# A change to a kernel

A Trainium2 kernel in Tile for eight cores. Each change is traced through the code before it is run; then its result is given, and at the end why.

## The inputs

From the reference program:

~~~python
kernel_name = 'mk_flamingo_gated_d1_seqx_r4_7771a1'
~~~

The reference program's inputs, by name, type and shape, before any split over the cores:

~~~text
x: bfloat16 [4, 1024, 256]
ctx_1024: bfloat16 [4, 154, 256]
g_xattn: bfloat16 [1]
g_ffn: bfloat16 [1]
L0_xattn_Wq: bfloat16 [256, 256]
L0_xattn_bq: bfloat16 [256]
L0_xattn_Wk: bfloat16 [256, 256]
L0_xattn_bk: bfloat16 [256]
L0_xattn_Wv: bfloat16 [256, 256]
L0_xattn_bv: bfloat16 [256]
L0_xattn_Wo: bfloat16 [256, 256]
L0_xattn_bo: bfloat16 [256]
L0_ffn_w_fc: bfloat16 [1024, 256]
L0_ffn_b_fc: bfloat16 [1024]
L0_ffn_w_proj: bfloat16 [256, 1024]
L0_ffn_b_proj: bfloat16 [256]
~~~

## The kernel

This version passes the check below.

~~~python
import contextlib
import ml_dtypes
import numpy as np
import concourse.bass as bass
import concourse.tile as tile
from concourse import mybir
from concourse.libnrt import PhysicalAddress, get_dma_mask_from_physical, logical_to_physical_core_id
ALL = ("core_a", "core_b", "hbm")
AB = ("core_a", "core_b")
GROUPS = [list(range(8))]
BF = mybir.dt.bfloat16
F32 = mybir.dt.float32
U16 = mybir.dt.uint16
U32 = mybir.dt.uint32
AF = mybir.ActivationFunctionType
OP = mybir.AluOpType
AX = mybir.AxisListType
B, S, D, H = 4, 1024, 256, 16
NK = 154
QR = NK // 2
NM = (S - NK) // 2
M0 = 128 - QR
FF = 1024
NEG = -1e10
TINY = float(2.0 ** -126)
ORDER = """
qb0 qb1 vPe W5 qk0:h x12 qb2 qk1:f x13 zs rd0 x11 qk4:h rd1 ze qk2:h rd4 zb kq0_1:h rd2 kq0_0:h bn1 ex0_1 bn3
qk5:h ag1 qk3:h ex0_0 ag3 vv1 d1:POOL rd5 vv3 bn2 kq12_0:f rd3 rs1 kq12_1:h ex12_0 xr1 kq6_0:h rs3 ex12_1 xm1
xc1 ag2 kq6_1:h d3:DVE d2:POOL ex6_0 xa1 xr3 xt1 ex6_1 xm3 xv1:DVE tgl W4 av0 vv2 xr2 rs2 xc3 xa3 av1 ri0 F1_1
ob0 xm2 ri1 ob1 ot0 F1_0 G1_1 aT0 xc2 xa2 wp0 R1_1 G1_0 ot1 xt3 aT1 e1_1 xv3:ACT R1_0 W2 wp1 xt2 F3_0 x10
xv2:ACT e1_0 c1_1 bn0 F3_1 A1_1:POOL G3_0 c1_0 ag0 vv0 d0:DVE F2_0 R3_0 G3_1 rs0 xr0 T1_1 A1_0:POOL G2_0 F2_1
xm0 e3_0 xc0 V1_1:ACT R3_1 T1_0 xa0 G2_1 c3_0 R2_0 V1_0:ACT W2 xt0 A3_0:POOL xv0:ACT W3 S1_0 e2_0 R2_1 F0_0
c2_0 e3_1 e2_1 A2_0:DVE F0_1 G0_0 c2_1 c3_1 A2_1:DVE A3_1:POOL T3_0 G0_1 R0_0 T2_0 S1_1 V3_0:ACT e0_0 V2_0:ACT
c0_0 R0_1 T3_1 A0_0:POOL S3_0 V3_1:ACT e0_1 O1 T2_1 c0_1 S3_1 A0_1:DVE V2_1:ACT T0_0 O3 T0_1 V0_0:ACT S2_0
V0_1:DVE S2_1 S0_0 O2 S0_1 O0
"""
SENT = (1, 3, 2, 0)
def input_shard_spec():
    return {
        "x": (AB, None, None),
        "ctx_1024": (AB, None, None),
        "L0_ffn_w_fc": (ALL, None),
        "L0_ffn_w_proj": (None, ALL),
    }
def _consts():
    eye = np.eye(128, dtype=np.float32)
    z = np.zeros((128, 120), np.float32)
    z[np.arange(128), 56 + np.arange(128) // 16] = 1.0
    toe = np.zeros((128, NK + QR), np.float32)
    u = np.arange(NK + QR)[None, :]
    q = np.arange(128)[:, None]
    toe[(u - QR) > q] = NEG
    return eye, z, toe
def kernel(tc: tile.TileContext, ins: dict, outs: list) -> None:
    nc = tc.nc
    out = outs[0]
    eye, z, toe = _consts()
    c0 = nc.inline_tensor(np.concatenate([eye, z], 1).astype(ml_dtypes.bfloat16), name="c_eye_z")
    c1 = nc.inline_tensor(toe[:QR].astype(ml_dtypes.bfloat16), name="c_toe")
    es = contextlib.ExitStack()
    with es:
        es.enter_context(tc.manual_schedule(engines={
            mybir.EngineType.PE, mybir.EngineType.DVE, mybir.EngineType.Activation, mybir.EngineType.Pool}))
        sb = es.enter_context(tc.sbuf_pool(name="sb", bufs=1))
        wk = es.enter_context(tc.sbuf_pool(name="wk", bufs=4))
        ph = es.enter_context(tc.psum_pool(name="ph", bufs=3))
        pt = es.enter_context(tc.psum_pool(name="pt", bufs=2))
        px = es.enter_context(tc.psum_pool(name="px", bufs=1))
        pf = es.enter_context(tc.psum_pool(name="pf", bufs=2))
        def hbank():
            return ph.tile([128, 512], F32, name="hbank", tag="hbank")
        def tbank():
            return pt.tile([128, 1024], BF, name="tbank", tag="tbank")
        def fbank():
            return pf.tile([128, 512], F32, name="fbank", tag="fbank")
        ones = sb.tile([128, 128], BF, name="ones")
        nc.vector.memset(ones[:], 1.0)
        mhalf = sb.tile([128, 4], F32, name="mhalf")
        nc.vector.memset(mhalf[:], -0.5)
        fb = px.tile([128, 128], F32, name="fillb", tag="fillb")
        def fill(lhsT, rhs, n):
            for _ in range(n):
                nc.tensor.matmul(fb[0:lhsT.shape[1], 0:rhs.shape[1]], lhsT=lhsT, rhs=rhs, start=True, stop=True)
        pid_sp = nc.sync.partition_id()
        par_sp = pid_sp % 2
        ctx = sb.tile([QR, 2, D], BF, name="ctx")
        nc.scalar.dma_start(out=ctx[:], in_=ins["ctx_1024"][0].rearrange("(t p) d -> p t d", p=QR))
        wsh = sb.tile([128, 512], BF, name="wsh")
        nc.scalar.dma_start(out=wsh[:, 0:256], in_=ins["L0_ffn_w_fc"][:, :])
        nc.scalar.dma_start(out=wsh[:, 256:512].rearrange("p (h k) -> p h k", h=2),
                            in_=ins["L0_ffn_w_proj"][:, :].rearrange("(h p) k -> p h k", p=128))
        def wload(name, eng):
            t = sb.tile([128, 2, D], BF, name="w_" + name)
            eng.dma_start(out=t[:], in_=ins[name][:, :].rearrange("(t p) n -> p t n", p=128))
            return t
        xt = sb.tile([128, 4, D], BF, name="xt")
        xin = ins["x"][0]
        nc.sync.dma_start(out=xt[0:QR, 0, :], in_=xin[bass.ds(par_sp * QR + 2 * NM, QR), :])
        nc.sync.dma_start(out=xt[QR:128, 0, :], in_=xin[bass.ds(par_sp * NM, M0), :])
        cz = sb.tile([128, 248], BF, name="cz")
        nc.scalar.dma_start(out=cz[:], in_=c0[:])
        wkk = wload("L0_xattn_Wk", nc.scalar)
        wo = wload("L0_xattn_Wo", nc.scalar)
        wq = wload("L0_xattn_Wq", nc.sync)
        nc.sync.dma_start(out=xt[:, 1:4, :],
                          in_=xin[bass.ds(par_sp * NM + M0, 384), :].rearrange("(p t) d -> p t d", t=3))
        maskb = sb.tile([QR, NK], BF, name="maskb")
        nc.sync.dma_start(out=maskb[:], in_=c1[:, bass.ds(QR - par_sp * QR, NK)])
        warm = sb.tile([128, 1], F32, name="warm")
        nc.scalar.activation(out=warm[:], in_=mhalf[:, 0:1], func=AF.Tanh)
        g2 = sb.tile([128, 2], BF, name="g2")
        brow = sb.tile([1, 4, D], BF, name="brow")
        auxG = sb.tile([128, 8, 384], BF, name="auxG")
        auxP = sb.tile([128, D], BF, name="auxP")
        nc.vector.memset(auxG[:, :, 0:128], 0.0)
        nc.vector.memset(auxP[:], 0.0)
        nc.gpsimd.dma_start(out=brow[:, 2, :], in_=ins["L0_xattn_bv"][:].unsqueeze(0))
        wv = wload("L0_xattn_Wv", nc.gpsimd)
        for i, n in ((1, "L0_xattn_bk"), (0, "L0_xattn_bq"), (3, "L0_xattn_bo")):
            nc.gpsimd.dma_start(out=brow[:, i, :], in_=ins[n][:].unsqueeze(0))
        nc.gpsimd.dma_start(out=g2[:, 0:1], in_=ins["g_xattn"][:].unsqueeze(0).to_broadcast([128, 1]))
        nc.sync.dma_start(out=g2[:, 1:2], in_=ins["g_ffn"][:].unsqueeze(0).to_broadcast([128, 1]))
        nc.sync.dma_start(out=auxG[16:17, :, 0:128], in_=ins["L0_ffn_b_fc"][:].unsqueeze(0).rearrange("o (r n) -> o r n", r=8))
        nc.sync.dma_start(out=auxP[64:65, :], in_=ins["L0_ffn_b_proj"][:].unsqueeze(0))
        ident = cz[:, 0:128]
        def Z(c, n):
            return cz[:, 128 + 56 - c:128 + 56 - c + n]
        txa = sb.tile([128, 4, 384], BF, name="txa")
        cha = sb.tile([128, 4, 128], BF, name="cha")
        nc.vector.memset(txa[:, :, 256:384], 0.0)
        nc.vector.memset(txa[:, :, 272:273], 1.0)
        nc.vector.memset(cha[:], 0.0)
        nc.vector.memset(cha[:, :, 64:65], 1.0)
        tx = [txa[:, t, :] for t in range(4)]
        ch = [cha[:, t, :] for t in range(4)]
        fill(ones[:], ones[:], 19)
        tg = sb.tile([128, 2], F32, name="tg")
        vP = sb.tile([QR, 2, H, 17], BF, name="vP")
        nc.vector.memset(vP[:, :, :, 16:17], 1.0)
        ds = [sb.tile([128, D], F32, name="d%d" % t) for t in range(4)]
        onek = sb.tile([1, NK], BF, name="onek")
        nc.vector.memset(onek[:], 1.0)
        x1 = sb.tile([128, 4, D], F32, name="x1")
        mv = sb.tile([128, 5, 2], F32, name="mv")
        st = sb.tile([128, 5, 6], F32, name="st")
        ve = sb.tile([128, 5, 2], F32, name="ve")
        rs = sb.tile([128, 5, 2], F32, name="rs")
        sq = sb.tile([128, 2], F32, name="sq")
        nc.vector.memset(sq[:, 0:1], 1.0)
        nc.vector.memset(sq[:, 1:2], 1.0 / 256)
        nmu = sb.tile([128, 1], F32, name="nmu")
        def bn(i):
            nc.vector.bn_stats(out=st[:, i, :], in_=x1[:, i, :])
        def ag(i):
            nc.vector.bn_aggr(out=mv[:, i, :], in_=st[:, i, :])
        def vv(i):
            nc.vector.scalar_tensor_tensor(out=ve[:, i, :], in0=mv[:, i, 1:2].to_broadcast([128, 2]), scalar=1e-5,
                                           in1=sq[:], op0=OP.add, op1=OP.mult)
        def rstd(i):
            nc.gpsimd.tensor_tensor(out=rs[:, i, :], in0=ve[:, i, :], in1=mhalf[:, 0:2], op=OP.pow)
        csp = fbank()
        for kk in range(2):
            for t in range(2):
                nc.tensor.matmul(csp[:, kk:kk + 1], lhsT=ctx[:, t, 128 * kk:128 * kk + 128],
                                 rhs=ones[0:QR, 0:1], start=(t == 0), stop=(t == 1))
        cmT = sb.tile([128, 2], BF, name="cmT")
        nc.vector.tensor_scalar(out=cmT[:], in0=csp[:, 0:2], scalar1=1.0 / NK, scalar2=None, op0=OP.mult)
        fill(ones[:], ones[:], 18)
        ctxTp = tbank()
        for kk in range(2):
            for t in range(2):
                nc.tensor.transpose(ctxTp[:, 256 * kk + 128 * t:256 * kk + 128 * t + QR],
                                    ctx[:, t, 128 * kk:128 * kk + 128], ident[0:QR, 0:QR])
        ctxT = sb.tile([128, 2, NK], BF, name="ctxT")
        nc.scalar.copy(out=ctxT[:].rearrange("p k (t j) -> p k t j", t=2),
                       in_=ctxTp[:, 0:512].rearrange("p (k t j) -> p k t j", k=2, t=2)[:, :, :, 0:QR])
        vmp = fbank()
        for m in range(2):
            nc.tensor.matmul(vmp[:, m:m + 1], lhsT=brow[:, 2, 128 * m:128 * m + 128], rhs=ones[0:1, 0:1],
                             start=True, stop=False)
            for kk in range(2):
                nc.tensor.matmul(vmp[:, m:m + 1], lhsT=wv[:, kk, 128 * m:128 * m + 128], rhs=cmT[:, kk:kk + 1],
                                 start=False, stop=(kk == 1))
        wam = sb.tile([128, 16], BF, name="wam")
        w3 = wsh[:].rearrange("p (b k) -> p b k", k=32)
        wc = sb.tile([128, 16], BF, name="wc")
        we = sb.tile([128, 16], BF, name="we")
        wt = sb.tile([128, 512], BF, name="wt")
        wt3 = wt[:].rearrange("p (b k) -> p b k", k=32)
        wqz = sb.tile([128, 512], BF, name="wqz")
        xn = sb.tile([128, D], BF, name="xn")
        vmB = sb.tile([128, 2, 128], BF, name="vmB")
        nc.vector.tensor_reduce(out=wam[:], in_=w3, axis=AX.X, op=OP.max, apply_absolute_value=True)
        nc.vector.bn_stats(out=st[:, 4, :], in_=xt[:, 0, :])
        nc.vector.tensor_scalar(out=we[:].bitcast(U16), in0=wam[:].bitcast(U16), scalar1=0x7F80,
                                scalar2=None, op0=OP.bitwise_and)
        nc.vector.bn_aggr(out=mv[:, 4, :], in_=st[:, 4, :])
        nc.vector.tensor_scalar(out=wc[:], in0=we[:], scalar1=TINY, scalar2=24.0, op0=OP.max, op1=OP.mult)
        vv(4)
        wcb = wc[:].unsqueeze(2).to_broadcast([128, 16, 32])
        nc.vector.tensor_tensor(out=wt3, in0=w3, in1=wcb, op=OP.add)
        rstd(4)
        nc.vector.scalar_tensor_tensor(out=nmu[:], in0=mv[:, 4, 0:1], scalar=-1.0, in1=rs[:, 4, 0:1],
                                       op0=OP.mult, op1=OP.mult)
        nc.scalar.activation(out=xn[:], in_=xt[:, 0, :], func=AF.Identity, scale=rs[:, 4, 0:1], bias=nmu[:])
        nc.vector.tensor_copy(out=vmB[:], in_=vmp[:, 0:2].unsqueeze(2).to_broadcast([128, 2, 128]))
        nc.vector.tensor_tensor(out=wqz[:].rearrange("p (b k) -> p b k", k=32), in0=wt3, in1=wcb, op=OP.subtract)
        nc.scalar.activation(out=tg[:, 0:1], in_=g2[:, 0:1], func=AF.Tanh)
        vp = hbank()
        for t in range(2):
            nc.tensor.matmul(vp[0:QR, D * t:D * t + D], lhsT=ones[0:1, 0:QR], rhs=brow[:, 2, :],
                             start=(t == 0), stop=False)
        for t in range(2):
            for kk in range(2):
                nc.tensor.matmul(vp[0:QR, D * t:D * t + D], lhsT=ctxT[:, kk, QR * t:QR * t + QR],
                                 rhs=wv[:, kk, :], start=False, stop=(t + kk == 2))
        kp = fbank()
        for m in range(2):
            nc.tensor.matmul(kp[:, m * NK:m * NK + NK], lhsT=brow[:, 1, 128 * m:128 * m + 128],
                             rhs=onek[:], start=(m == 0), stop=False)
        for m in range(2):
            for kk in range(2):
                nc.tensor.matmul(kp[:, m * NK:m * NK + NK], lhsT=wkk[:, kk, 128 * m:128 * m + 128],
                                 rhs=ctxT[:, kk, :], start=False, stop=(m + kk == 2))
        kT = sb.tile([128, 2, NK], BF, name="kT")
        nc.scalar.copy(out=kT[:].rearrange("p m j -> p (m j)"), in_=kp[:, 0:2 * NK])
        cp = fbank()
        nc.tensor.matmul(cp[:, 0:256], lhsT=ones[0:1, 0:128], rhs=brow[:, 3, :], start=True, stop=False)
        qp = hbank()
        for m in range(2):
            nc.tensor.matmul(qp[:, m * QR:m * QR + QR], lhsT=brow[:, 0, 128 * m:128 * m + 128],
                             rhs=ones[0:1, 0:QR], start=(m == 0), stop=False)
        for kk in range(2):
            nc.tensor.matmul(cp[:, 0:256], lhsT=vmB[:, kk, :], rhs=wo[:, kk, :], start=False, stop=(kk == 1))
        xnTp = tbank()
        for kk in range(2):
            nc.tensor.transpose(xnTp[:, 128 * kk:128 * kk + QR], xn[0:QR, 128 * kk:128 * kk + 128],
                                ident[0:QR, 0:QR])
        xnT = sb.tile([128, 2, QR], BF, name="xnT")
        nc.scalar.copy(out=xnT[:], in_=xnTp[:, 0:256].rearrange("p (k j) -> p k j", k=2)[:, :, 0:QR])
        ctg = sb.tile([128, D], F32, name="ctg")
        nc.scalar.activation(out=ctg[:], in_=cp[:, 0:256], func=AF.Copy, scale=tg[:, 0:1])
        fill(ones[:], ones[:], 2)
        wtp = tbank()
        for i in range(4):
            nc.tensor.transpose(wtp[:, 128 * i:128 * i + 128], wqz[:, 128 * i:128 * i + 128], ident)
        wsend = sb.tile([128, 512], BF, name="wsend")
        nc.scalar.copy(out=wsend[:], in_=wtp[:, 0:512])
        wall = sb.tile([128, 8, 512], BF, name="wall")
        rv = [sb.tile([128, 8, D], BF, name="rv%d" % t) for t in range(4)]
        cc = es.enter_context(tc.collective(replica_groups=GROUPS, shared_outs=[wall[:], auxG[:]] + [r[:] for r in rv], sems=6))
        inc = cc.remote_dma_broadcast_einops(wall[:], wsend[:], remote_sem=cc.sems[4], repeat="R p f -> S p R f")
        cc.wait_inc(cc.sems[4], inc, acquire=[wall[:]])
        for m in range(2):
            for kk in range(2):
                nc.tensor.matmul(qp[:, m * QR:m * QR + QR], lhsT=wq[:, kk, 128 * m:128 * m + 128],
                                 rhs=xnT[:, kk, :], start=False, stop=(m + kk == 2))
        qbd = sb.tile([128, 2, 8, QR], BF, name="qbd")
        def qblock(i):
            m, a, b_ = ((0, 0, 3), (0, 3, 8), (1, 0, 8))[i]
            nc.vector.tensor_tensor(
                out=qbd[:, m, a:b_],
                in0=qp[:, m * QR:m * QR + QR].unsqueeze(1).to_broadcast([128, b_ - a, QR]),
                in1=Z(0, 8)[:, a:b_].unsqueeze(2).to_broadcast([128, b_ - a, QR]), op=OP.mult)
        xqs = [sb.tile([128, 3, 128], BF, name="xq%d" % t) for t in range(4)]
        def expo(out_, amax):
            nc.vector.tensor_scalar(out=out_.bitcast(U32), in0=amax.bitcast(U32), scalar1=0x7F800000,
                                    scalar2=None, op0=OP.bitwise_and)
        def shift(out_, e, n):
            nc.vector.tensor_scalar(out=out_, in0=e.unsqueeze(2).to_broadcast([128, n, 2]),
                                    scalar1=TINY, scalar2=24.0, op0=OP.max, op1=OP.mult)
        amx = [sb.tile([128, 8], F32, name="amx%d" % t) for t in range(4)]
        ebx = [sb.tile([128, 8], F32, name="ebx%d" % t) for t in range(4)]
        def center(t, eng):
            eng.tensor_scalar(out=ds[t][:], in0=x1[:, t, :], scalar1=mv[:, t, 0:1], scalar2=None, op0=OP.subtract)
        def xred(t):
            nc.vector.tensor_reduce(out=amx[t][:], in_=ds[t][:].rearrange("p (b k) -> p b k", k=32),
                                    axis=AX.X, op=OP.max, apply_absolute_value=True)
        def xm(t):
            nc.vector.tensor_scalar(out=ebx[t][:], in0=amx[t][:], scalar1=rs[:, t, 1:2], scalar2=16 * TINY,
                                    op0=OP.mult, op1=OP.max)
        def xc(t):
            hi = ebx[t][:].bitcast(U16).rearrange("p (b h) -> p b h", h=2)[:, :, 1:2]
            nc.vector.tensor_scalar(out=tx[t][:, 256:272].bitcast(U16).rearrange("p (b h) -> p b h", h=2),
                                    in0=hi.to_broadcast([128, 8, 2]), scalar1=0x7F80, scalar2=0x0040,
                                    op0=OP.bitwise_and, op1=OP.bitwise_or)
        def xa(t):
            c3 = tx[t][:, 256:272].rearrange("p (b h) -> p b h", h=2)
            nc.vector.scalar_tensor_tensor(out=tx[t][:, 0:256].rearrange("p (b k) -> p b k", k=32),
                                           in0=ds[t][:].rearrange("p (b k) -> p b k", k=32), scalar=rs[:, t, 0:1],
                                           in1=c3[:, :, 0:1].to_broadcast([128, 8, 32]), op0=OP.mult, op1=OP.add)
        xps = {}
        def copy(eng, out_, in_):
            if eng == "ACT":
                nc.scalar.copy(out=out_, in_=in_)
            else:
                nc.vector.tensor_copy(out=out_, in_=in_)
        def xtr(t):
            xp = xps[t] = tbank()
            for kk in range(3):
                nc.tensor.transpose(xp[:, 128 * kk:128 * kk + 128], tx[t][:, 128 * kk:128 * kk + 128], ident)
        def xv(t, eng):
            copy(eng, xqs[t][:].rearrange("p a b -> p (a b)"), xps[t][:, 0:384])
        negm = sb.tile([QR, H], BF, name="negm")
        pT = sb.tile([QR, 2, H, QR], BF, name="pT")
        rds = {}
        def qk(g, bank):
            lp = bank()
            hs = list(range(3 * g, min(3 * g + 3, H)))
            n = len(hs)
            reg = lp[0:QR, 0:n * NK].rearrange("p (h k) -> p h k", k=NK)
            rds[g] = (reg, hs[0], n)
            nc.tensor.matmul(reg, lhsT=ident[0:QR, 0:QR],
                             rhs=maskb[:].unsqueeze(1).to_broadcast([QR, n, NK]), start=True, stop=False)
            for i, h in enumerate(hs):
                nc.tensor.matmul(lp[0:QR, i * NK:(i + 1) * NK], lhsT=qbd[:, h // 8, h % 8, :],
                                 rhs=kT[:, h // 8, :], start=False, stop=(i == n - 1))
        def rd(g):
            reg, h0, n = rds[g]
            nc.vector.tensor_reduce(out=negm[:, h0:h0 + n], in_=reg, axis=AX.X, op=OP.max, negate=True)
        lts = {}
        def kq(h0, n, t, bank):
            lt = lts[h0, t] = bank()
            reg = lt[0:QR, 0:n * QR].rearrange("p (h k) -> p h k", k=QR)
            nc.tensor.matmul(reg, lhsT=maskb[:, QR * t:QR * t + QR],
                             rhs=ident[0:QR, 0:QR].unsqueeze(1).to_broadcast([QR, n, QR]),
                             start=True, stop=False)
            for a, b_ in ((h0, min(8, h0 + n)), (max(8, h0), h0 + n)):
                if a < b_:
                    nc.tensor.matmul(lt[0:QR, (a - h0) * QR:(b_ - h0) * QR],
                                     lhsT=kT[:, a // 8, QR * t:QR * t + QR],
                                     rhs=qbd[:, a // 8, a % 8:a % 8 + b_ - a, :], start=False, stop=False)
            for i in range(n):
                nc.tensor.matmul(lt[0:QR, i * QR:(i + 1) * QR],
                                 lhsT=negm[:, h0 + i:h0 + i + 1].to_broadcast([QR, QR]),
                                 rhs=ident[0:QR, 0:QR], start=False, stop=(i == n - 1))
        def ex(h0, n, t):
            nc.scalar.activation(out=pT[:, t, h0:h0 + n, :].rearrange("p h q -> p (h q)"),
                                 in_=lts[h0, t][0:QR, 0:n * QR], func=AF.Exp, scale=0.25)
        zsend = sb.tile([16, 384], BF, name="zsend")
        zz = {}
        def zsum():
            sp = zz["b"] = fbank()
            for kk in range(2):
                nc.tensor.matmul(sp[0:16, 0:128], lhsT=Z(8 * kk, 16), rhs=wsend[:, 128 * kk:128 * kk + 128],
                                 start=(kk == 0), stop=(kk == 1))
            nc.tensor.matmul(sp[0:16, 128:384], lhsT=Z(0, 16), rhs=wsend[:, 256:512], start=True, stop=True)
        def zev():
            nc.scalar.activation(out=zsend[:], in_=zz["b"][0:16, 0:384], func=AF.Copy, scale=-1.0)
        def zbc():
            inc = cc.remote_dma_broadcast_einops(auxG[0:16, :, :], zsend[:], remote_sem=cc.sems[5],
                                                 repeat="R p f -> S p R f")
            cc.wait_inc(cc.sems[5], inc, acquire=[auxG[0:16, :, :]])
            for r in range(8):
                nc.sync.dma_start(out=auxP[8 * r:8 * r + 8, :], in_=auxG[0:8, r, 128:384])
        aT = sb.tile([128, 2, 128], BF, name="aT")
        nc.gpsimd.tensor_copy(out=aT[:, :, QR:128], in_=vmB[:, :, QR:128])
        att = {}
        rinv = sb.tile([QR, H], F32, name="rinv")
        ob = sb.tile([QR, H, 16], BF, name="ob")
        obf = ob[:].rearrange("p h d -> p (h d)")
        PARTS = ((0, 12), (12, 16))
        def av(i):
            if i == 0:
                att["op"] = fbank()
            op_ = att["op"]
            for h in range(*PARTS[i]):
                for t in range(2):
                    nc.tensor.matmul(op_[0:QR, 17 * h:17 * h + 17], lhsT=pT[:, t, h, :], rhs=vP[:, t, h, :],
                                     start=(t == 0), stop=(t == 1))
        def op3(i):
            a, b_ = PARTS[i]
            return att["op"][0:QR, 17 * a:17 * b_].rearrange("p (h d) -> p h d", d=17)
        def ri(i):
            a, b_ = PARTS[i]
            nc.vector.reciprocal(out=rinv[:, a:b_], in_=op3(i)[:, :, 16])
        def obm(i):
            a, b_ = PARTS[i]
            nc.vector.tensor_tensor(out=ob[:, a:b_], in0=op3(i)[:, :, 0:16],
                                    in1=rinv[:, a:b_].unsqueeze(2).to_broadcast([QR, b_ - a, 16]), op=OP.mult)
        def otr(kk):
            oTp = att["oT", kk] = tbank()
            nc.tensor.transpose(oTp[:, 0:QR], obf[:, 128 * kk:128 * kk + 128], ident[0:QR, 0:QR])
        def aTc(kk):
            nc.vector.tensor_copy(out=aT[:, kk, 0:QR], in_=att["oT", kk][:, 0:QR])
        def wom(kk):
            if kk == 0:
                att["wo"] = fbank()
                nc.tensor.matmul(att["wo"][:, 0:256], lhsT=ones[0:1, 0:128], rhs=brow[:, 3, :], start=True, stop=False)
            nc.tensor.matmul(att["wo"][:, 0:256], lhsT=aT[:, kk, :], rhs=wo[:, kk, :], start=False, stop=(kk == 1))
        def gate(t, src):
            nc.vector.scalar_tensor_tensor(out=x1[:, t, :], in0=src[:, 0:256], scalar=tg[:, 0:1], in1=xt[:, t, :],
                                           op0=OP.mult, op1=OP.add)
        def plus(t):
            nc.gpsimd.tensor_tensor(out=x1[:, t, :], in0=xt[:, t, :], in1=ctg[:], op=OP.add)
        def vPe():
            nc.scalar.copy(out=vP[:, :, :, 0:16], in_=vp[0:QR, :].rearrange("p (t h d) -> p t h d", t=2, d=16))
        def tgl():
            nc.scalar.activation(out=tg[:, 1:2], in_=g2[:, 1:2], func=AF.Tanh)
            nc.scalar.activation(out=warm[:], in_=mhalf[:, 0:1], func=AF.Gelu)
        hfs = [sb.tile([128, 2, 512], F32, name="hf%d" % t) for t in range(4)]
        ths = [sb.tile([128, 2, 512], BF, name="th%d" % t) for t in range(4)]
        hqs = [sb.tile([128, 9, 128], BF, name="hq%d" % t) for t in range(4)]
        hps = {}
        def fc1(t, half):
            xq = xqs[t]
            hp = hps[t, half] = hbank()
            for kk in range(2):
                nc.tensor.matmul(hp[:], lhsT=xq[:, kk, :],
                                 rhs=wall[:, 4 * half:4 * half + 4, 128 * kk:128 * kk + 128],
                                 start=(kk == 0), stop=False)
            nc.tensor.matmul(hp[:], lhsT=xq[:, 2, :], rhs=auxG[:, 4 * half:4 * half + 4, 0:128],
                             start=False, stop=True)
        def gelu(t, half):
            nc.scalar.activation(out=hfs[t][:, half, :], in_=hps[t, half][:], func=AF.Gelu)
        amh = [sb.tile([128, 2, 16], F32, name="amh%d" % t) for t in range(4)]
        def hred(t, half):
            nc.vector.tensor_reduce(out=amh[t][:, half, :], in_=hfs[t][:, half, :].rearrange("p (b k) -> p b k", k=32),
                                    axis=AX.X, op=OP.max, apply_absolute_value=True)
        ebh = [sb.tile([128, 2, 16], F32, name="ebh%d" % t) for t in range(4)]
        def he(t, half):
            expo(ebh[t][:, half, :], amh[t][:, half, :])
        def hc(t, half):
            shift(ch[t][:, 32 * half:32 * half + 32].rearrange("p (b h) -> p b h", h=2), ebh[t][:, half, :], 16)
        def hadd(t, half, eng):
            cb = ch[t][:, 32 * half:32 * half + 32].rearrange("p (b h) -> p b h", h=2)[:, :, 0:1]
            eng.tensor_tensor(out=ths[t][:, half, :].rearrange("p (b k) -> p b k", k=32),
                              in0=hfs[t][:, half, :].rearrange("p (b k) -> p b k", k=32),
                              in1=cb.to_broadcast([128, 16, 32]), op=OP.add)
        tps = {}
        def htr(t, half):
            tp = tps[t, half] = tbank()
            for j in range(4):
                nc.tensor.transpose(tp[:, 128 * j:128 * j + 128], ths[t][:, half, 128 * j:128 * j + 128], ident)
            if half:
                nc.tensor.transpose(tp[:, 512:640], ch[t], ident)
        def hv(t, half, eng):
            n = 640 if half else 512
            copy(eng, hqs[t][:].rearrange("p a b -> p (a b)")[:, 512 * half:512 * half + n],
                 tps[t, half][:, 0:n])
        fps = {}
        def fc2(t, half):
            hq = hqs[t]
            if half == 0:
                fps[t] = fbank()
            fp = fps[t]
            for j in range(4 * half, 4 * half + 4):
                nc.tensor.matmul(fp[:, 0:256], lhsT=hq[:, j, :], rhs=wall[:, j, 256:512],
                                 start=(j == 0), stop=False)
            if half:
                nc.tensor.matmul(fp[:, 0:256], lhsT=hq[:, 8, :], rhs=auxP[:], start=False, stop=True)
        obs = [sb.tile([128, D], BF, name="ob%d" % t) for t in range(4)]
        def final(t):
            nc.vector.scalar_tensor_tensor(out=obs[t][:], in0=fps[t][:, 0:256], scalar=tg[:, 1:2], in1=x1[:, t, :],
                                           op0=OP.mult, op1=OP.add)
        def receivers():
            for arm in tc.SwitchCoreId([mybir.EngineType.Pool], n=512):
                rank = arm.logical % 8
                phys = [logical_to_physical_core_id(arm.logical - rank + r, arm.node_id_4, trn_type="TRN2")
                        for r in range(8)]
                assert phys[rank] == arm.pa.phys, (phys, arm)
                dst = PhysicalAddress.from_phys(phys[0])
                masks = [get_dma_mask_from_physical(p, phys[0]) for p in phys]
                for i, t in enumerate(SENT):
                    cc.remote_dma(rv[t][:, rank, :], obs[t][:], remote_sem=cc.sems[i], pid=dst.pnc,
                                  routing_id=arm.pa.rid, dma_engine_mask=masks[rank])
                if rank == 0:
                    for i, t in enumerate(SENT):
                        cc.wait_inc(cc.sems[i], sum(m.bit_count() for m in masks), acquire=[rv[t][:]])
        def store(t):
            r4 = rv[t][:].rearrange("q (b p) d -> q p b d", p=2)
            om = out[:, 0:2 * NM, :].rearrange("b (p r) d -> r p b d", p=2)
            oa = out[:, 2 * NM:S, :].rearrange("b (p r) d -> r p b d", p=2)
            for p in range(2):
                if t == 0:
                    nc.sync.dma_start(out=oa[:, p], in_=r4[0:QR, p])
                    nc.sync.dma_start(out=om[0:M0, p], in_=r4[QR:128, p])
                else:
                    nc.sync.dma_start(out=om[M0:NM, p].rearrange("(q t) b d -> t q b d", t=3)[t - 1], in_=r4[:, p])
        tasks = {"vPe": vPe, "tgl": tgl, "x10": lambda: gate(0, att["wo"]),
                 "zs": zsum, "ze": zev, "zb": zbc}
        def task(name, eng):
            if name in tasks:
                return tasks[name]()
            veng = nc.gpsimd if eng == "POOL" else nc.vector
            kind, rest = name[:2], name[2:]
            if kind in ("kq", "ex"):
                h0, t = (int(v) for v in rest.split("_"))
                n = min(6, H - h0)
                return kq(h0, n, t, fbank if eng == "f" else hbank) if kind == "kq" else ex(h0, n, t)
            if kind == "qk":
                return qk(int(rest), fbank if eng == "f" else hbank)
            if kind == "xv":
                return xv(int(rest), eng)
            simple = {"qb": qblock, "rd": rd, "bn": bn, "ag": ag, "vv": vv, "rs": rstd, "xr": xred, "xm": xm,
                      "xc": xc, "xa": xa, "xt": xtr, "x1": plus, "av": av, "ri": ri, "ob": obm,
                      "ot": otr, "aT": aTc, "wp": wom}
            if kind in simple:
                return simple[kind](int(rest))
            c, rest = name[0], name[1:]
            if c == "d":
                return center(int(rest), veng)
            if c == "O":
                return final(int(rest))
            if c == "W":
                return fill(ones[:], ones[:], int(rest))
            t, h = (int(v) for v in rest.split("_"))
            if c == "A":
                return hadd(t, h, veng)
            if c == "V":
                return hv(t, h, eng)
            return {"F": fc1, "G": gelu, "R": hred, "e": he, "c": hc, "T": htr, "S": fc2}[c](t, h)
        for item in ORDER.split():
            name, _, eng = item.partition(":")
            task(name, eng)
        receivers()
        with tc.If(pid_sp == 0):
            for t in SENT:
                store(t)
~~~

## The check

Each version is built for the chip and then run in the instruction-level simulator with its race detector on. The run must end, and the outputs must be finite and agree with the reference within bounds. A version can fail by a data race, a semaphore race, a deadlock, NaN or inf, wrong values, a read of memory that it has not written, or a refusal by the build. The simulator fills memory that was never written with NaN and refuses most reads of bytes that still belong to an earlier tile. Tile gives a tile its slot at its first write; tiles of one tag take their slots in the order in which the code first writes them, while other ready work may be reordered; a deadlock over slots is found when the kernel is built. The race detector takes semaphore waits and drains, with what follows from them, as order. Queue order serves between TensorE's matmuls and transposes, except in the row-tile case below; on another engine it does not order a compute instruction's write after an earlier compute instruction's read, whatever the distance. It also counts as data races, when nothing orders them, two engines on one PSUM bank and 32-partition quadrant, reads included; two matmuls from different row tiles of one tiling mode into one bank and quadrant; and two Pool instructions in which different Q7 cores both read or both write the same 16 partitions, the cores being counted from each operand's start partition. A wait on an engine's compute instruction covers its earlier compute instructions. Most reads of SBUF or PSUM bytes last written under another tensor's name are refused, padding included.

## Change 1, to the kernel above

~~~diff
--- before.py
+++ after.py
@@ -24,17 +24,17 @@
 NEG = -1e10
 TINY = float(2.0 ** -126)
 ORDER = """
-qb0 qb1 vPe W5 qk0:h x12 qb2 qk1:f x13 zs rd0 x11 qk4:h rd1 ze qk2:h rd4 zb kq0_1:h rd2 kq0_0:h bn1 ex0_1 bn3
-qk5:h ag1 qk3:h ex0_0 ag3 vv1 d1:POOL rd5 vv3 bn2 kq12_0:f rd3 rs1 kq12_1:h ex12_0 xr1 kq6_0:h rs3 ex12_1 xm1
-xc1 ag2 kq6_1:h d3:DVE d2:POOL ex6_0 xa1 xr3 xt1 ex6_1 xm3 xv1:DVE tgl W4 av0 vv2 xr2 rs2 xc3 xa3 av1 ri0 F1_1
-ob0 xm2 ri1 ob1 ot0 F1_0 G1_1 aT0 xc2 xa2 wp0 R1_1 G1_0 ot1 xt3 aT1 e1_1 xv3:ACT R1_0 W2 wp1 xt2 F3_0 x10
-xv2:ACT e1_0 c1_1 bn0 F3_1 A1_1:POOL G3_0 c1_0 ag0 vv0 d0:DVE F2_0 R3_0 G3_1 rs0 xr0 T1_1 A1_0:POOL G2_0 F2_1
-xm0 e3_0 xc0 V1_1:ACT R3_1 T1_0 xa0 G2_1 c3_0 R2_0 V1_0:ACT W2 xt0 A3_0:POOL xv0:ACT W3 S1_0 e2_0 R2_1 F0_0
-c2_0 e3_1 e2_1 A2_0:DVE F0_1 G0_0 c2_1 c3_1 A2_1:DVE A3_1:POOL T3_0 G0_1 R0_0 T2_0 S1_1 V3_0:ACT e0_0 V2_0:ACT
-c0_0 R0_1 T3_1 A0_0:POOL S3_0 V3_1:ACT e0_1 O1 T2_1 c0_1 S3_1 A0_1:DVE V2_1:ACT T0_0 O3 T0_1 V0_0:ACT S2_0
-V0_1:DVE S2_1 S0_0 O2 S0_1 O0
+qb2 vPe W4 zs x11 qb0 qk5:h qb1 qk3:f ze x12 rd5 qk2:h rd3 zb x13 qk1:h rd2 rd1 W4 kq6_1:h bn1 qk0:h ag1 ex6_1
+d1:POOL qk4:h rd0 kq6_0:h vv1 bn2 rs1 xr1 kq0_1:h ex6_0 ag2 rd4 d2:POOL kq0_0:f ex0_1 xm1 xc1 bn3 kq12_1:h
+ex0_0 ag3 xa1 d3:POOL ex12_1 vv3 W2 av0 vv2 xr2 rs3 xr3 kq12_0:h ri0 rs2 xt1 xm3 ex12_0 ob0 xv1:ACT xc3 W5 ot0
+xa3 av1 tgl F1_0 ri1 aT0 ob1 xm2 ot1 wp0 xc2 aT1 xa2 wp1 G1_0 xt3 x10 xt2 xv3:ACT F1_1 bn0 xv2:ACT ag0 F3_1
+R1_0 d0:POOL G1_1 vv0 e1_0 F2_0 R1_1 G3_1 rs0 e1_1 F2_1 xr0 G2_0 c1_0 xm0 A1_0:POOL c1_1 F3_0 xc0 G2_1 xa0
+R2_0 xt0 A1_1:POOL G3_0 T1_0 xv0:DVE e2_0 V1_0:ACT W2 F0_1 c2_0 R3_0 A2_0:POOL R2_1 F0_0 G0_1 e3_0 e2_1 T2_0
+c2_1 R0_1 G0_0 S1_0 A2_1:POOL V2_0:ACT T1_1 R0_0 S2_0 V1_1:ACT e0_0 e0_1 c0_0 c0_1 T2_1 A0_0:DVE A0_1:POOL
+S1_1 V2_1:ACT c3_0 T0_0 O1 A3_0:POOL T0_1 V0_0:ACT R3_1 S2_1 V0_1:ACT N1 e3_1 T3_0 O2 S0_0 V3_0:ACT c3_1 N2
+A3_1:DVE S0_1 T3_1 O0 S3_0 V3_1:ACT N0 W3 S3_1 O3 N3
 """
-SENT = (1, 3, 2, 0)
+SENT = (1, 2, 0, 3)
 def input_shard_spec():
     return {
         "x": (AB, None, None),
@@ -188,59 +188,54 @@
         wt = sb.tile([128, 512], BF, name="wt")
         wt3 = wt[:].rearrange("p (b k) -> p b k", k=32)
         wqz = sb.tile([128, 512], BF, name="wqz")
-        xn = sb.tile([128, D], BF, name="xn")
+        xn = sb.tile([QR, D], BF, name="xn")
         vmB = sb.tile([128, 2, 128], BF, name="vmB")
+        xs, xm_, xv_, xr_ = st[0:QR, 4, :], mv[0:QR, 4, :], ve[0:QR, 4, 0:1], rs[0:QR, 4, 0:1]
+        nc.vector.bn_stats(out=xs, in_=xt[0:QR, 0, :])
         nc.vector.tensor_reduce(out=wam[:], in_=w3, axis=AX.X, op=OP.max, apply_absolute_value=True)
-        nc.vector.bn_stats(out=st[:, 4, :], in_=xt[:, 0, :])
+        nc.vector.bn_aggr(out=xm_, in_=xs)
         nc.vector.tensor_scalar(out=we[:].bitcast(U16), in0=wam[:].bitcast(U16), scalar1=0x7F80,
                                 scalar2=None, op0=OP.bitwise_and)
-        nc.vector.bn_aggr(out=mv[:, 4, :], in_=st[:, 4, :])
+        nc.vector.tensor_scalar(out=xv_, in0=xm_[:, 1:2], scalar1=1e-5, scalar2=None, op0=OP.add)
+        nc.gpsimd.tensor_tensor(out=xr_, in0=xv_, in1=mhalf[0:QR, 0:1], op=OP.pow)
         nc.vector.tensor_scalar(out=wc[:], in0=we[:], scalar1=TINY, scalar2=24.0, op0=OP.max, op1=OP.mult)
-        vv(4)
         wcb = wc[:].unsqueeze(2).to_broadcast([128, 16, 32])
         nc.vector.tensor_tensor(out=wt3, in0=w3, in1=wcb, op=OP.add)
-        rstd(4)
-        nc.vector.scalar_tensor_tensor(out=nmu[:], in0=mv[:, 4, 0:1], scalar=-1.0, in1=rs[:, 4, 0:1],
+        nc.vector.scalar_tensor_tensor(out=nmu[0:QR], in0=xm_[:, 0:1], scalar=-1.0, in1=xr_,
                                        op0=OP.mult, op1=OP.mult)
-        nc.scalar.activation(out=xn[:], in_=xt[:, 0, :], func=AF.Identity, scale=rs[:, 4, 0:1], bias=nmu[:])
+        nc.scalar.activation(out=xn[:], in_=xt[0:QR, 0, :], func=AF.Identity, scale=xr_, bias=nmu[0:QR])
+        nc.vector.tensor_tensor(out=wqz[:].rearrange("p (b k) -> p b k", k=32), in0=wt3, in1=wcb, op=OP.subtract)
         nc.vector.tensor_copy(out=vmB[:], in_=vmp[:, 0:2].unsqueeze(2).to_broadcast([128, 2, 128]))
-        nc.vector.tensor_tensor(out=wqz[:].rearrange("p (b k) -> p b k", k=32), in0=wt3, in1=wcb, op=OP.subtract)
-        nc.scalar.activation(out=tg[:, 0:1], in_=g2[:, 0:1], func=AF.Tanh)
+        kp = fbank()
+        for m in range(2):
+            nc.tensor.matmul(kp[:, m * NK:m * NK + NK], lhsT=brow[:, 1, 128 * m:128 * m + 128],
+                             rhs=onek[:], start=(m == 0), stop=False)
+        qp = hbank()
+        for m in range(2):
+            nc.tensor.matmul(qp[:, m * QR:m * QR + QR], lhsT=brow[:, 0, 128 * m:128 * m + 128],
+                             rhs=ones[0:1, 0:QR], start=(m == 0), stop=False)
+        for m in range(2):
+            for kk in range(2):
+                nc.tensor.matmul(kp[:, m * NK:m * NK + NK], lhsT=wkk[:, kk, 128 * m:128 * m + 128],
+                                 rhs=ctxT[:, kk, :], start=False, stop=(m + kk == 2))
+        fill(ones[:], ones[:], 2)
+        xnTp = tbank()
+        for kk in range(2):
+            nc.tensor.transpose(xnTp[:, 128 * kk:128 * kk + QR], xn[:, 128 * kk:128 * kk + 128],
+                                ident[0:QR, 0:QR])
+        xnT = sb.tile([128, 2, QR], BF, name="xnT")
+        nc.scalar.copy(out=xnT[:], in_=xnTp[:, 0:256].rearrange("p (k j) -> p k j", k=2)[:, :, 0:QR])
+        kT = sb.tile([128, 2, NK], BF, name="kT")
+        nc.scalar.copy(out=kT[:].rearrange("p m j -> p (m j)"), in_=kp[:, 0:2 * NK])
+        fill(ones[:], ones[:], 2)
         vp = hbank()
         for t in range(2):
             nc.tensor.matmul(vp[0:QR, D * t:D * t + D], lhsT=ones[0:1, 0:QR], rhs=brow[:, 2, :],
                              start=(t == 0), stop=False)
-        for t in range(2):
-            for kk in range(2):
-                nc.tensor.matmul(vp[0:QR, D * t:D * t + D], lhsT=ctxT[:, kk, QR * t:QR * t + QR],
-                                 rhs=wv[:, kk, :], start=False, stop=(t + kk == 2))
-        kp = fbank()
-        for m in range(2):
-            nc.tensor.matmul(kp[:, m * NK:m * NK + NK], lhsT=brow[:, 1, 128 * m:128 * m + 128],
-                             rhs=onek[:], start=(m == 0), stop=False)
         for m in range(2):
             for kk in range(2):
-                nc.tensor.matmul(kp[:, m * NK:m * NK + NK], lhsT=wkk[:, kk, 128 * m:128 * m + 128],
-                                 rhs=ctxT[:, kk, :], start=False, stop=(m + kk == 2))
-        kT = sb.tile([128, 2, NK], BF, name="kT")
-        nc.scalar.copy(out=kT[:].rearrange("p m j -> p (m j)"), in_=kp[:, 0:2 * NK])
-        cp = fbank()
-        nc.tensor.matmul(cp[:, 0:256], lhsT=ones[0:1, 0:128], rhs=brow[:, 3, :], start=True, stop=False)
-        qp = hbank()
-        for m in range(2):
-            nc.tensor.matmul(qp[:, m * QR:m * QR + QR], lhsT=brow[:, 0, 128 * m:128 * m + 128],
-                             rhs=ones[0:1, 0:QR], start=(m == 0), stop=False)
-        for kk in range(2):
-            nc.tensor.matmul(cp[:, 0:256], lhsT=vmB[:, kk, :], rhs=wo[:, kk, :], start=False, stop=(kk == 1))
-        xnTp = tbank()
-        for kk in range(2):
-            nc.tensor.transpose(xnTp[:, 128 * kk:128 * kk + QR], xn[0:QR, 128 * kk:128 * kk + 128],
-                                ident[0:QR, 0:QR])
-        xnT = sb.tile([128, 2, QR], BF, name="xnT")
-        nc.scalar.copy(out=xnT[:], in_=xnTp[:, 0:256].rearrange("p (k j) -> p k j", k=2)[:, :, 0:QR])
-        ctg = sb.tile([128, D], F32, name="ctg")
-        nc.scalar.activation(out=ctg[:], in_=cp[:, 0:256], func=AF.Copy, scale=tg[:, 0:1])
-        fill(ones[:], ones[:], 2)
+                nc.tensor.matmul(qp[:, m * QR:m * QR + QR], lhsT=wq[:, kk, 128 * m:128 * m + 128],
+                                 rhs=xnT[:, kk, :], start=False, stop=(m + kk == 2))
         wtp = tbank()
         for i in range(4):
             nc.tensor.transpose(wtp[:, 128 * i:128 * i + 128], wqz[:, 128 * i:128 * i + 128], ident)
@@ -248,13 +243,21 @@
         nc.scalar.copy(out=wsend[:], in_=wtp[:, 0:512])
         wall = sb.tile([128, 8, 512], BF, name="wall")
         rv = [sb.tile([128, 8, D], BF, name="rv%d" % t) for t in range(4)]
-        cc = es.enter_context(tc.collective(replica_groups=GROUPS, shared_outs=[wall[:], auxG[:]] + [r[:] for r in rv], sems=6))
+        cc = es.enter_context(tc.collective(replica_groups=GROUPS, shared_outs=[wall[:], auxG[:]] + [r[:] for r in rv],
+                                            sems=6))
         inc = cc.remote_dma_broadcast_einops(wall[:], wsend[:], remote_sem=cc.sems[4], repeat="R p f -> S p R f")
         cc.wait_inc(cc.sems[4], inc, acquire=[wall[:]])
-        for m in range(2):
+        nc.scalar.activation(out=tg[:, 0:1], in_=g2[:, 0:1], func=AF.Tanh)
+        cp = fbank()
+        nc.tensor.matmul(cp[:, 0:256], lhsT=ones[0:1, 0:128], rhs=brow[:, 3, :], start=True, stop=False)
+        for kk in range(2):
+            nc.tensor.matmul(cp[:, 0:256], lhsT=vmB[:, kk, :], rhs=wo[:, kk, :], start=False, stop=(kk == 1))
+        ctg = sb.tile([128, D], F32, name="ctg")
+        nc.scalar.activation(out=ctg[:], in_=cp[:, 0:256], func=AF.Copy, scale=tg[:, 0:1])
+        for t in range(2):
             for kk in range(2):
-                nc.tensor.matmul(qp[:, m * QR:m * QR + QR], lhsT=wq[:, kk, 128 * m:128 * m + 128],
-                                 rhs=xnT[:, kk, :], start=False, stop=(m + kk == 2))
+                nc.tensor.matmul(vp[0:QR, D * t:D * t + D], lhsT=ctxT[:, kk, QR * t:QR * t + QR],
+                                 rhs=wv[:, kk, :], start=False, stop=(t + kk == 2))
         qbd = sb.tile([128, 2, 8, QR], BF, name="qbd")
         def qblock(i):
             m, a, b_ = ((0, 0, 3), (0, 3, 8), (1, 0, 8))[i]
@@ -453,20 +456,18 @@
         def final(t):
             nc.vector.scalar_tensor_tensor(out=obs[t][:], in0=fps[t][:, 0:256], scalar=tg[:, 1:2], in1=x1[:, t, :],
                                            op0=OP.mult, op1=OP.add)
-        def receivers():
+        def send(t):
             for arm in tc.SwitchCoreId([mybir.EngineType.Pool], n=512):
                 rank = arm.logical % 8
                 phys = [logical_to_physical_core_id(arm.logical - rank + r, arm.node_id_4, trn_type="TRN2")
                         for r in range(8)]
                 assert phys[rank] == arm.pa.phys, (phys, arm)
-                dst = PhysicalAddress.from_phys(phys[0])
                 masks = [get_dma_mask_from_physical(p, phys[0]) for p in phys]
-                for i, t in enumerate(SENT):
-                    cc.remote_dma(rv[t][:, rank, :], obs[t][:], remote_sem=cc.sems[i], pid=dst.pnc,
-                                  routing_id=arm.pa.rid, dma_engine_mask=masks[rank])
+                cc.remote_dma(rv[t][:, rank, :], obs[t][:], remote_sem=cc.sems[t],
+                              pid=PhysicalAddress.from_phys(phys[0]).pnc, routing_id=arm.pa.rid,
+                              dma_engine_mask=masks[rank])
                 if rank == 0:
-                    for i, t in enumerate(SENT):
-                        cc.wait_inc(cc.sems[i], sum(m.bit_count() for m in masks), acquire=[rv[t][:]])
+                    cc.wait_inc(cc.sems[t], sum(k.bit_count() for k in masks), acquire=[rv[t][:]])
         def store(t):
             r4 = rv[t][:].rearrange("q (b p) d -> q p b d", p=2)
             om = out[:, 0:2 * NM, :].rearrange("b (p r) d -> r p b d", p=2)
@@ -502,6 +503,8 @@
                 return center(int(rest), veng)
             if c == "O":
                 return final(int(rest))
+            if c == "N":
+                return send(int(rest))
             if c == "W":
                 return fill(ones[:], ones[:], int(rest))
             t, h = (int(v) for v in rest.split("_"))
@@ -513,7 +516,6 @@
         for item in ORDER.split():
             name, _, eng = item.partition(":")
             task(name, eng)
-        receivers()
         with tc.If(pid_sp == 0):
             for t in SENT:
                 store(t)
~~~

### Trace

1. The diff, hunk by hunk.
   - ORDER is replaced. It touches tags `hbank` (3 slots), `tbank` (2) and `fbank` (2), and moves d3 and d0 to Pool, xv0 to DVE.
   - `SENT` becomes (1, 2, 0, 3).
   - The preamble shrinks `xn` to [77, 256] and takes the statistics of index 4 on 77 rows. It reorders `kp`, `qp`, `xnTp` and `vp`, and finishes `qp` before `wtp`.
   - The collective is only rewrapped. After it come Tanh into `tg[:, 0:1]`, then `cp`, `ctg` and the end of `vp`.
   - `receivers` becomes `send(t)`, with `cc.sems[t]`, one switch per tile. `N` dispatches it and the final `receivers()` call goes.

2. Statistics on 77 rows: is any unwritten row read? The writers are `bn_stats(out=xs, in_=xt[0:QR, 0, :])`, `bn_aggr(out=xm_...)`, the add into `xv_`, Pool's pow into `xr_`, and `nmu[0:QR]`. The readers are `bn_aggr`, the add into `xv_`, Pool's pow, the `nmu` product and the activation into `xn[:]`, all on rows 0 to 76. `vv(4)` and `rstd(4)` are gone and nothing else reads index 4. The transposes read `xn[:, ...]` with `ident[0:QR, 0:QR]`, so K = 77 on both. `xv_` and `xm_` do not shadow `xv` or `xm`. Pool operands are in SBUF, starting at partition 0. Legal and fully written.

3. Early PSUM slots. `fbank` goes csp(0), vmp(1), kp(0), cp(1). kp needs `cmT` to have read csp, and cp needs `vmB` to have read vmp; both copies stand earlier and wait on no later PE work. `hbank` goes qp(0), vp(1). `tbank` goes ctxTp(0), xnTp(1), wtp(0), with ctxT's copy earlier. On ACT the order is ctxT, xn, xnT, kT, wsend, tg, ctg; each waits only on PE work printed above it. No cycle.

4. Does splitting the accumulation groups lose bits? `vp` gets its bias at t = 0 with start True, and t = 1 with start False into cleared columns, so it overwrites. The ctxT matmuls come later into the same bank with start False and add. In between PE writes qp, wtp and cp, which are other tiles, so other banks. The Trainium skill's PSUM page limits `first_mm`'s clearing to the bank and quadrants written. `kp` and `qp` have the same shape: start only at m = 0. Values kept.

5. `hbank` through ORDER, each entry with the reader that frees its slot: qk5(2); qk2(0) after qb2, qb0, qb1; qk1(1) after vPe; kq6_1(2) after rd5; qk0(0) after rd2; qk4(1) after rd1; kq6_0(2) after ex6_1; kq0_1(0) after rd0; kq12_1(1) after rd4; kq12_0(2) after ex6_0; F1_0(0) after ex0_1; F1_1(1) after ex12_1; F3_1(2) after ex12_0; F2_0(0) after G1_0; F2_1(1) after G1_1; F3_0(2) after G3_1; F0_1(0) after G2_0; F0_0(1) after G2_1. Every reader is printed before the new first write, so no slot wait points forward.

6. `fbank`: zs(0) after kT; qk3(1) after ctg; kq0_0(0) after ze; av(1) after rd3; wp0(0) after ex0_0; S1(1) after ob1; S2(0) after x10; S0(1) after O1; S3(0) after O2. The order string shows `O1` well before `S0_0`, and `O2` before `S3_0`. Closed.

7. `tbank`: xt1(1) after xnT; ot0(0) after wsend; ot1(1) after xv1; xt3(0) after aT0; xt2(1) after aT1; xt0(0) after xv3; T1_0(1) after xv2; T2_0(0) after xv0; T1_1(1) after V1_0; T2_1(0) after V2_0; T0_0(1) after V1_1; T0_1(0) after V2_1; T3_0(1) after V0_0; T3_1(0) after V0_1. All hold.

8. Is some value read before its task? kq6 needs negm heads 6 to 11: rd2 and rd3 come first. kq0 needs rd0 and rd1: first. kq12 needs rd4 and rd5: first. qk5 and qk3 use m = 1, written by qb2; qk2 uses heads 6 to 8, written by qb1 and qb2; qk1 uses qb1. av0 covers heads 0 to 11 and follows ex6 and ex0 for both t. av1 follows both ex12 calls. ot0 needs heads 0 to 7 (ob0); ot1 needs ob0 and ob1. tiles 1, 3, 2 and 0 each run bn, ag, d, vv, rs, xr, xm, xc, xa, xt, xv with producers before readers (for tile 2, vv2, then rs2, then xm2). For tile 3: G3_0, R3_0, e3_0, c3_0, A3_0, T3_0, V3_0, S3_0; half 1 has R3_1, e3_1, c3_1, A3_1, T3_1, V3_1, S3_1. T3_1 transposes `ch[3]` after c3_0 and c3_1. Every item of the old string except a few W fills is present.

9. av1 now follows ri0 and ob0, in the same `op` bank. Does its start destroy heads 0 to 11, or race with the reads? Clearing affects bits, not data, and those groups are finished; av1's columns 204 to 271 are disjoint from 0 to 203. PE against DVE in one bank is serialised inside the tile by Tile's bank dependencies, so av1 waits for ob0. ri0 and ob0 need nothing from av1, so the wait ends.

10. Moved engines. `center(t, nc.gpsimd)` reads SBUF `x1` and `mv` and writes `ds`; d1 and d2 already have that operand form, and no PSUM is involved. xv0 on DVE reads bf16 PSUM into SBUF, which the PSUM page permits. Pool's operands all start at partition 0, so core ownership agrees.

11. `tg[:, 0:1]` is now written after wsend. Its readers, the `ctg` activation and x10's `gate`, follow. `ctg` is read by x11, x12 and x13, later. Column 1 is written by tgl, long before O1.

12. `send`: semaphores first. sems 0 to 3 each serve one tile: eight senders add the popcounts of their masks, and rank 0 waits once for `sum(k.bit_count() for k in masks)`. Sems 4 and 5 stay with the broadcasts. Each semaphore has one wait with the full sum, so a different tile's increments cannot meet it.

13. Can rank 0's Pool, stopped in N1's wait, hold up work that others need? After N1 the remaining items are e3_1, T3_0, O2, S0_0, V3_0:ACT, c3_1, N2, A3_1:DVE, S0_1, T3_1, O0, S3_0, V3_1:ACT, N0, W3, S3_1, O3, N3. No Pool compute remains; the last is A3_0, before N1. PE, DVE and ACT run on. Other ranks' arms hold no `cc.wait_inc`, and their sends proceed in the same order 1, 2, 0, 3. Both broadcasts were issued before N1. No cross-core cycle.

14. Data of the send: each N follows its O, so `obs[t]` is written first (O1/N1, O2/N2, O0/N0, O3/N3). `rv[t]` is in `shared_outs`, has its own tag and is acquired before `store(t)` under `pid_sp == 0`. All eight rank slices of `rv[t][:, rank, :]` are written. How the builder joins four switches placed between other engines' instructions is not printed, so that part stays unseen; the switch names only Pool.

15. Weighing. SBUF and PSUM totals do not grow. No slot wait, unwritten read, lost bit or ambiguous wait was found. The riskiest new access is the interleaved `send(1)`, with rank 0 waiting in the middle of the stream; `A3_0:POOL` before `N1` and `A3_1:DVE` after it close that. The forecast is a pass, with the remaining doubt on the repeated switch.

Verdict before the run: it passes the check (chance of passing: 82 in 100).

### Result

The version passed the check.

## Why change 1 passed

A near version read memory that it had not written, or went out of bounds:

~~~text
concourse.bass_interp.WorkerFailure: Worker process crashed during simulation: 1 (exit code 1)
Worker 1 raised RuntimeError: Attempt to read data for sbuf tensor rv1_296 (id: 52) accessed memory that's uninitialized
~~~

From that version to this one:

~~~diff
--- before.py
+++ after.py
@@ -25,15 +25,15 @@
 TINY = float(2.0 ** -126)
 ORDER = """
-qb0 qb1 vPe W5 qk0:h x12 qb2 qk1:f x13 zs rd0 x11 qk4:h rd1 ze qk2:h rd4 zb kq0_1:h rd2 kq0_0:h bn1 ex0_1 bn3
-qk5:h ag1 qk3:h ex0_0 ag3 vv1 d1:POOL rd5 vv3 bn2 kq12_0:f rd3 rs1 kq12_1:h ex12_0 xr1 kq6_0:h rs3 ex12_1 xm1
-xc1 ag2 kq6_1:h d3:DVE d2:POOL ex6_0 xa1 xr3 xt1 ex6_1 xm3 xv1:DVE tgl W4 av0 vv2 xr2 rs2 xc3 xa3 av1 ri0 F1_1
-ob0 xm2 ri1 ob1 ot0 F1_0 G1_1 aT0 xc2 xa2 wp0 R1_1 G1_0 ot1 xt3 aT1 e1_1 xv3:ACT R1_0 W2 wp1 xt2 F3_0 x10
-xv2:ACT e1_0 c1_1 bn0 F3_1 A1_1:POOL G3_0 c1_0 ag0 vv0 d0:DVE F2_0 R3_0 G3_1 rs0 xr0 T1_1 A1_0:POOL G2_0 F2_1
-xm0 e3_0 xc0 V1_1:ACT R3_1 T1_0 xa0 G2_1 c3_0 R2_0 V1_0:ACT W2 xt0 A3_0:POOL xv0:ACT W3 S1_0 e2_0 R2_1 F0_0
-c2_0 e3_1 e2_1 A2_0:DVE F0_1 G0_0 c2_1 c3_1 A2_1:DVE A3_1:POOL T3_0 G0_1 R0_0 T2_0 S1_1 V3_0:ACT e0_0 V2_0:ACT
-c0_0 R0_1 T3_1 A0_0:POOL S3_0 V3_1:ACT e0_1 O1 T2_1 c0_1 S3_1 A0_1:DVE V2_1:ACT T0_0 O3 T0_1 V0_0:ACT S2_0
-V0_1:DVE S2_1 S0_0 O2 S0_1 O0
+qb2 vPe W4 zs x11 qb0 qk5:h qb1 qk3:f ze x12 rd5 qk2:h rd3 zb x13 qk1:h rd2 rd1 W4 kq6_1:h bn1 qk0:h ag1 ex6_1
+d1:POOL qk4:h rd0 kq6_0:h vv1 bn2 rs1 xr1 kq0_1:h ex6_0 ag2 rd4 d2:POOL kq0_0:f ex0_1 xm1 xc1 bn3 kq12_1:h
+ex0_0 ag3 xa1 d3:POOL ex12_1 vv3 W2 av0 vv2 xr2 rs3 xr3 kq12_0:h ri0 rs2 xt1 xm3 ex12_0 ob0 xv1:ACT xc3 W5 ot0
+xa3 av1 tgl F1_0 ri1 aT0 ob1 xm2 ot1 wp0 xc2 aT1 xa2 wp1 G1_0 xt3 x10 xt2 xv3:ACT F1_1 bn0 xv2:ACT ag0 F3_1
+R1_0 d0:POOL G1_1 vv0 e1_0 F2_0 R1_1 G3_1 rs0 e1_1 F2_1 xr0 G2_0 c1_0 xm0 A1_0:POOL c1_1 F3_0 xc0 G2_1 xa0
+R2_0 xt0 A1_1:POOL G3_0 T1_0 xv0:DVE e2_0 V1_0:ACT W2 F0_1 c2_0 R3_0 A2_0:POOL R2_1 F0_0 G0_1 e3_0 e2_1 T2_0
+c2_1 R0_1 G0_0 S1_0 A2_1:POOL V2_0:ACT T1_1 R0_0 S2_0 V1_1:ACT e0_0 e0_1 c0_0 c0_1 T2_1 A0_0:DVE A0_1:POOL
+S1_1 V2_1:ACT c3_0 T0_0 O1 A3_0:POOL T0_1 V0_0:ACT R3_1 S2_1 V0_1:ACT N1 e3_1 T3_0 O2 S0_0 V3_0:ACT c3_1 N2
+A3_1:DVE S0_1 T3_1 O0 S3_0 V3_1:ACT N0 W3 S3_1 O3 N3
 """
-SENT = (1, 3, 2, 0)
+SENT = (1, 2, 0, 3)
 def input_shard_spec():
     return {
~~~

The riskiest place is the removal of the final `receivers()` call. After it, `rv[t]` is filled only by `send(t)`, reached only through `if c == "N": return send(int(rest))`, so only if ORDER holds N items. The new ORDER holds `N1`, `N2`, `N0` and `N3`, each after its `O1`, `O2`, `O0`, `O3`, and all before the `tc.If(pid_sp == 0)` block.

The near version differs only in ORDER and `SENT`. Its ORDER has no N item, so no `cc.remote_dma` into any `rv` and no `cc.wait_inc` on sems 0 to 3 is issued. `store` begins with `SENT[0]`, which is 1, and reads `rv1`; the message names `rv1_296` as "uninitialized". `SENT` begins with 1 in both versions, so the missing N items are the cause, not `SENT`.

The deciding rule, that a read of unwritten memory is refused, is in the message. In the passing version each core pushes its slice `rv[t][:, rank, :]`. `cc.wait_inc(cc.sems[t], ...)` with `acquire=[rv[t][:]]` makes rank 0's later reads in `store` wait for the full count; by default it holds no engine. A chip run is not run here.

The trace in hindsight. The forecast was right. Step 14 decided it: "each N follows its O", all eight rank slices of `rv[t]` are written, and `rv[t]` is acquired before `store(t)`, so every `rv[t]` is filled before `store`.

Step 13 is false in "rank 0's Pool, stopped in N1's wait": here `cc.wait_inc` on the slot `cc.sems[t]`, without `block_collective=True`, executes nothing and stops no engine. Step 15 repeats it in "rank 0 waiting in the middle of the stream"; `A3_0:POOL` before `N1` therefore protects nothing.

Step 3 is false in "each waits only on PE work": `xn` reads DVE's `nmu`, Pool's `xr_` and the loaded `xt`; `tg` reads the loaded `g2`. No cycle follows.

The slot lists of steps 5 to 7 recount correctly. Steps 1 and 10 omit the moved A items, and `V0_1` and `xv1`, which both move from DVE to ACT. Step 8 is false in "except a few W fills": the new string holds every W item of the old one and one more `W4`. Step 14 left the join of four switches open; the pass settles it for the checker.

To carry over. When a fixed call is replaced by a dispatched task, check that the schedule string contains that task for every buffer that a later block reads, and that each one follows its producer.
